# A change to a kernel

A Trainium2 kernel in raw Bass. Each change is traced through the code before it is run; then its result is given, and at the end why.

## The inputs

From the reference program:

~~~python
kernel_name = 'mk_adaln_d1_jaxref_r4_e1a56e'
~~~

The reference program's inputs, by name, type and shape:

~~~text
L0_attn_x: float32 [4, 2048, 256]
L0_attn_w_qkv: float32 [256, 768]
L0_attn_w_proj: float32 [256, 256]
L0_attn_b_proj: float32 [256]
L0_ffn_gate_w: float32 [8, 256]
L0_ffn_w_gate: float32 [8, 256, 352]
L0_ffn_w_up: float32 [8, 256, 352]
L0_ffn_w_down: float32 [8, 352, 256]
L0_ffn_sw_gate: float32 [256, 704]
L0_ffn_sw_up: float32 [256, 704]
L0_ffn_sw_down: float32 [704, 256]
L0_c: float32 [4, 256]
L0_wmod: float32 [256, 1536]
~~~

## The kernel

This version passes the check below. Parts that the changes do not touch are left out, as marked.

~~~python
from contextlib import ExitStack
import numpy as np
import concourse.bass as bass
from concourse import mybir
F32 = mybir.dt.float32
BF16 = mybir.dt.bfloat16
U32 = mybir.dt.uint32
ALU = mybir.AluOpType
ACT = mybir.ActivationFunctionType
AX = mybir.AxisListType
ds = bass.ds
P = 128
B, S, D = 4, 2048, 256
DC = D // P
H, HD = 16, 16
HALF = HD // 2
ST = 512
TPS = ST // P
SPB = S // ST
NT = S // P
HG = 4
GROUPS = B * H // HG
GPB = H // HG
# ... lines 24 to 27 left out
E, F, FS = 8, 352, 704
EPS = 1e-5
# ... lines 30 to 37 left out
TOPK = 2
NST = B * SPB
REGION = B * S + ST
# ... lines 41 to 49 left out
def block_kernel(nc, x, w_qkv, w_proj, b_proj, gate_w, w_gate, w_up, w_down, sw_gate, sw_up, sw_down,
# ... lines 51 to 65 left out
    o_dram = nc.dram_tensor("attn_out", (GROUPS * S, HG * HD), F32, kind="Internal").ap()
    x1_dram = nc.dram_tensor("x_mid", (B * S, D), F32, kind="Internal").ap()
    h2_dram = nc.dram_tensor("h2_t", (B * SPB * P, DC * ST), F32, kind="Internal").ap()
    rows_dram = nc.dram_tensor("expert_rows", (E * REGION, D), F32, kind="Internal").ap()
    made_dram = nc.dram_tensor("expert_made", (NB * ST, D), F32, kind="Internal").ap()
    with ExitStack() as whole:
        def keep(name, shape, dt):
            return whole.enter_context(nc.sbuf_tensor(name, shape, dt))
        C = dict(
            ident=keep("ident", [P, P], F32), ident_b=keep("ident_b", [P, P], BF16),
# ... lines 76 to 91 left out
def stand_alone(eng, held):
    eng.sem_inc(held, 1)
def setup_stage(nc, C, ident_dram, cond, wmod, gate_w):
    with ExitStack() as ctx:
        def sb(name, shape, dt=F32):
            return ctx.enter_context(nc.sbuf_tensor(name, shape, dt))
        def sem(name):
            return ctx.enter_context(nc.semaphore(name))
# ... lines 100 to 121 left out
        ident, ident_b, mod_t = C["ident"], C["ident_b"], C["mod_t"]
# ... lines 123 to 125 left out
        def _(sp):
            sp.dma_start(c_row[:, :], cond).then_inc(loaded, 16)
            sp.dma_start(ident[:, :], ident_dram).then_inc(loaded, 16)
# ... lines 129 to 131 left out
        def _(act):
            act.wait_ge(loaded, 16 * loads)
            act.activation(c_exp[:, :], c_row[:, :], ACT.Exp, scale=-1.0).then_inc(exp_done, 1)
        @block.vector
        def _(v):
            v.wait_ge(exp_done, 1)
            v.tensor_scalar(c_den[:, :], c_exp[:, :], 1.0, None, ALU.add).then_inc(dve, 1)
# ... lines 139 to 147 left out
            v.tensor_copy(c_rep[:, :, :], c_t[:, :, :].rearrange("p c b -> p (c b)").unsqueeze(2)
                          .to_broadcast([P, DC * B, P])).then_inc(c_t_done, 1)
# ... lines 150 to 168 left out
            v.tensor_copy(C["sb"][:, :, :], ps_g[:, :, 0, :])
# ... lines 170 to 194 left out
def qkv_stage(nc, C, x_flat, w_qkv, cos_dram, sin_dram, qk_dram, v_dram):
    QK = 2 * D
    QC = QK // P
    NST = B * SPB
    with ExitStack() as ctx:
        def sb(name, shape, dt=F32):
            return ctx.enter_context(nc.sbuf_tensor(name, shape, dt))
        def ps(name, shape, dt=F32):
            return ctx.enter_context(nc.psum_tensor(name, shape, dt))
        def sem(name):
            return ctx.enter_context(nc.semaphore(name))
        ident, mod_t = C["ident"], C["mod_t"]
# ... lines 207 to 209 left out
        x_in = sb("x_in", [P, 2, TPS, D])
        stats = sb("stats", [P, TPS, 6])
        mv = sb("mv", [P, TPS, 2])
        var = sb("var", [P, TPS])
        rstd = sb("rstd", [P, TPS])
        power = sb("power", [P, TPS])
# ... lines 216 to 227 left out
        held = sem("p1_held")
# ... lines 229 to 232 left out
        stat_done = sem("p1_stat")
        dve_own = sem("p1_dve_own")
        pool_own = sem("p1_pool_own")
        rstd_done = sem("p1_rstd")
# ... lines 237 to 243 left out
        turned = sem("p1_turned")
# ... lines 245 to 253 left out
        def _(sp):
            def load(u, slot, turn):
                sp.wait_ge(x_read, u + 1)
                sp.dma_start(x_in[:, slot, :, :], x_flat[ds(u * ST, ST), :].rearrange("(t p) d -> p t d", p=P)) \
                    .then_inc(x_loaded[slot], 16)
            def body(b, last_batch):
                for s in range(SPB):
# ... lines 261 to 265 left out
                    for hg in range(GPB):
                        row = b * (GPB * S) + (hg * S + s * ST)
# ... lines 268 to 289 left out
            for slot in range(2):
                sp.wait_ge(qk_stored[slot], 16 * QK_DMAS * (NST // 2 + 1))
                sp.wait_ge(v_stored[slot], 16 * V_DMAS * (NST // 2 + 1))
        @block.gpsimd
        def _(pool):
            pool.memset(v_out[:, :, :, :, :].rearrange("p a t h w -> p (a t h w)"), 0.0).then_inc(pool_own, 1)
            pool.wait_ge(pool_own, 1)
            pool.memset(v_out[:, :, :, :, HD:HD + 1].rearrange("p a t h w -> p (a t h) w"), 1.0).then_inc(const_init, 1)
            pool.memset(power[:, :], -0.5).then_inc(pool_own, 1)
            pool.wait_ge(pool_own, 2)
            pool.sem_inc(sum_done, 2)
            pool.sem_inc(part3, 2)
            def rstds(u):
                pool.wait_ge(stat_done, u + 1)
                stand_alone(pool, held)
                pool.tensor_scalar(var[:, :], mv[:, :, 1], EPS, None, ALU.add).then_inc(pool_own, 1)
                pool.wait_ge(pool_own, u + 3)
                pool.tensor_tensor(rstd[:, :], var[:, :], power[:, :], ALU.pow).then_inc(rstd_done, 1)
            def add(u, t):
                n = u * TPS + t
                pool.wait_ge(rope_done, n + 1 + 2)
                pool.wait_ge(turned, n + 1)
                pool.tensor_tensor(qk[:, t % 2, :], rot_c[:, t % 2, :], rot_s[:, t % 2, :], ALU.add).then_inc(sum_done, 1)
            def third(u, t, slot):
                pool.wait_ge(part2, u * TPS + (t + 1))
                pool.tensor_tensor(parts[:, slot, 2, :, t * P:(t + 1) * P], rest[:, t % 2, :, :],
                                   parts[:, slot, 1, :, t * P:(t + 1) * P], ALU.subtract).then_inc(part3, 1)
            def body(b, last_batch):
                for s in range(SPB):
                    u = b * SPB + s
                    add(u, 0)
                    if not (last_batch and s == SPB - 1):
                        rstds(u + 1)
                    add(u, 1)
                    third(u, 0, s % 2)
                    add(u, 2)
                    third(u, 1, s % 2)
                    add(u, 3)
                    third(u, 2, s % 2)
                    third(u, 3, s % 2)
# ... lines 330 to 334 left out
        def _(v):
# ... lines 336 to 338 left out
            def stat(u, slot, turn):
                v.wait_ge(x_loaded[slot], turn * 16)
# ... lines 341 to 347 left out
                last.then_inc(stat_done, 1)
            def normalise(u, slot):
                v.wait_ge(rstd_done, u + 1)
                for t in range(TPS):
                    ins = v.tensor_scalar(xn[:, slot, t, :], x_in[:, slot, t, :], mv[:, t, 0:1], rstd[:, t:t + 1],
                                          ALU.subtract, ALU.mult)
                    ins.then_inc(xn_done, 1)
                v.wait_ge(xn_done, (u + 1) * TPS)
                v.sem_inc(x_read, 1)
# ... lines 357 to 370 left out
            def leave(u, t, slot):
# ... lines 372 to 374 left out
                v.tensor_tensor(rest[:, t % 2, :, :], ps_x[:, t % 2, :, :],
                                parts[:, slot, 0, :, t * P:(t + 1) * P], ALU.subtract).then_inc(rest_done, 1)
            def body(b, last_batch):
                for s in range(SPB):
                    u = b * SPB + s
                    more = not (last_batch and s == SPB - 1)
                    turn = b * 2 + ((s + 1) // 2 + 1)
# ... lines 382 to 400 left out
        def _(act):
# ... lines 402 to 410 left out
            def take_v(u, t, slot, turn):
                if t == 0:
                    act.wait_ge(v_stored[slot], turn * (16 * V_DMAS))
                act.wait_ge(qk_done, u * TPS + (t + 1))
                act.activation(v_out[:, slot, t, :, 0:HD],
                               ps_v[:, t % 2, 0:D].rearrange("p (h d) -> p h d", d=HD), ACT.Copy).then_inc(v_done, 1)
            def first(u, t, slot, turn):
                if t == 0:
                    act.wait_ge(qk_stored[slot], turn * (16 * QK_DMAS))
                act.wait_ge(turned, u * TPS + (t + 1 + 2))
# ... lines 421 to 426 left out
            def body(b, last_batch):
                for s in range(SPB):
                    u, slot = b * SPB + s, s % 2
                    turn = b * 2 + (s // 2 + 1)
# ... lines 431 to 450 left out
        def _(pe):
            pe.sem_inc(turned, 2)
# ... lines 453 to 473 left out
            def turn_qk(u, t):
# ... lines 475 to 479 left out
                last.then_inc(turned, 1)
            def body(b, last_batch):
                for s in range(SPB):
                    u = b * SPB + s
                    products(u, 0, s % 2)
                    products(u, 1, s % 2)
                    turn_qk(u, 0)
                    products(u, 2, s % 2)
                    turn_qk(u, 1)
                    products(u, 3, s % 2)
                    if not (last_batch and s == SPB - 1):
                        turn_h(u + 1, (s + 1) % 2)
                    turn_qk(u, 2)
                    turn_qk(u, 3)
# ... lines 494 to 498 left out
def attention_stage(nc, C, qk_dram, v_dram, o_dram):
    MROWS = 2
    NQ = SPB
# ... lines 502 to 520 left out
    with ExitStack() as ctx:
        def sb(name, shape, dt=F32):
            return ctx.enter_context(nc.sbuf_tensor(name, shape, dt))
        def ps(name, shape, dt=F32):
            return ctx.enter_context(nc.psum_tensor(name, shape, dt))
        def sem(name):
            return ctx.enter_context(nc.semaphore(name))
        ident, ident_b = C["ident"], C["ident_b"]
# ... lines 529 to 539 left out
        o_t = sb("o_t", [P, 2, ST])
# ... lines 541 to 544 left out
        ps_o = ps("ps_o", [P, ST])
        ps_t = ps("ps_t", [P, TPS, P])
        held = sem("p2_held")
        init = sem("p2_init")
        pool_own = sem("p2_pool_own")
# ... lines 550 to 556 left out
        max_own = sem("p2_max_own")
# ... lines 558 to 567 left out
        def _(sp):
# ... lines 569 to 587 left out
            def store_o(g, k):
                sp.wait_ge(o_done, g * NQ + (k + 1 + 1))
                row = g * S + (NQ - 1 - k) * ST
# ... lines 591 to 593 left out
            def body(it, par, loads, maxima):
                g = it * 2 + par
                store_max(g, par, 1)
                for k in range(NQ):
                    if k == 2 and maxima:
                        store_max(g + 1, 1 - par, 0)
                    if loads:
                        sp.wait_ge(scored, g * STEPS + 2 * (LAST_OF[k] + 1))
                        load_region(g + 2, par, NQ - 1 - k)
                    store_o(g, k)
                if loads:
                    sp.wait_ge(pv_done, g * NPOS + (NPOS + PSLOTS))
                    load_v(g + 2, par)
# ... lines 607 to 621 left out
        def _(pool):
            pool.memset(mask_qk[:, :], 0.0).then_inc(pool_own, 1)
            pool.memset(mask_kq[:, :], 0.0).then_inc(pool_own, 1)
            pool.memset(piece_rest[:, :, :].rearrange("p n k -> p (n k)"), LOWEST).then_inc(init, 1)
            pool.wait_ge(pool_own, 2)
# ... lines 627 to 633 left out
        def _(act):
            act.sem_inc(exp_done, 2)
            act.sem_inc(o_copied, 1)
            def copy_o(g, k):
                act.wait_ge(pv_done, g * NPOS + (LAST_OF[k] + 1 + PSLOTS))
                act.wait_ge(o_turned, g * NQ + (k + 1))
                act.activation(o_t[:, k % 2, :], ps_o[:, :], ACT.Copy).then_inc(o_copied, 1)
            with act.Fori(0, GROUPS) as g:
                for u, (qt, kc) in enumerate(POSITIONS):
                    j = max(0, kc - TPS * qt)
                    for pair in range(2):
# ... lines 645 to 647 left out
                        act.activation(probs[:, u % PSLOTS, 2 * pair:2 * pair + 2, j * P:ST],
                                       ps_s[:, pair, :, j * P:ST], ACT.Exp, scale=SCALE).then_inc(exp_done, 1)
# ... lines 650 to 653 left out
        def _(v):
# ... lines 655 to 657 left out
            def piece(gm, what, count):
# ... lines 659 to 663 left out
                v.tensor_reduce(dst, ps_m[:, count_slot[0], 0:w], AX.X, ALU.max).then_inc(m_taken, 1)
            count_slot = [0]
            def negate(gm, l, count):
                v.wait_ge(m_taken, count + 2)
                v.tensor_reduce(nmax[l][:, :], (piece_late, piece_rest)[l][:, :, :], AX.X, ALU.max, negate=True) \
                    .then_inc(max_own, 1)
            def cut(gm, l, count, slot):
# ... lines 671 to 674 left out
                v.tensor_tensor(low[0:n, l, :], ps_m[0:n, slot, 0:P], top[0:n, l, :], ALU.subtract).then_inc(max_cut, 1)
# ... lines 676 to 701 left out
            def body(it, par, maxima):
                g = it * 2 + par
                base = g * NITEM + (NITEM - 1)
                stored = ((max_in[par][0], (it + 1) * (16 * MAX_DMAS)),
                          (max_in[1 - par][1], (it + 1) * (16 * MAX_DMAS)))
                for u in range(NPOS):
                    for i in items_at(u):
                        if maxima or i == 0:
                            item(g + 1, i, base, stored)
                    if u - 3 in LAST_OF:
                        divide(g, LAST_OF.index(u - 3))
                if maxima:
                    negate(g + 1, 1, base + NITEM)
                divide(g, NQ - 1)
# ... lines 716 to 724 left out
        def _(pe):
# ... lines 726 to 728 left out
            def item(gm, i, base, slot, turn):
# ... lines 730 to 732 left out
                if isinstance(what, str):
                    l = 1 if what == "turn rest" else 0
                    pe.wait_ge(max_own, (gm - l) * 2 + (l + 1))
                    stand_alone(pe, held)
                    pe.transpose(ps_m[0:COUNT[l][0], bank, 0:P], nmax[l][:, :], ident[:, :]).then_inc(m_done, 1)
                    return
                kt, qi, h = what
                if i == 1 or ITEMS[i - 1][0] != kt:
                    pe.wait_ge(qk_in[slot][kt], turn * (16 * LOADS))
# ... lines 742 to 763 left out
            def values(g, u, slot, pair):
# ... lines 765 to 769 left out
                for h in (2 * pair, 2 * pair + 1):
                    last = pe.matmul(ps_o[h * VW:(h + 1) * VW, j * P:ST], vs[:, slot, kc, h * VW:(h + 1) * VW],
# ... lines 772 to 775 left out
            def turn_o(g, k):
                pe.wait_ge(o_copied, g * NQ + (k + 1 + 1))
                pe.wait_ge(o_done, g * NQ + (k + 1))
                for t in range(TPS):
                    last = pe.transpose(ps_t[:, t, :], o_t[:, k % 2, t * P:(t + 1) * P], ident[:, :])
                last.then_inc(o_turned, 1)
            def body(it, par, maxima):
# ... lines 783 to 785 left out
                for u, (qt, kc) in enumerate(POSITIONS):
# ... lines 787 to 792 left out
                    for step in range(4):
                        if step < 2:
                            scores(g, u, par, step)
                        elif u > 0:
                            values(g, u - 1, par, step - 2)
                        for i in todo[len(todo) * step // 4:len(todo) * (step + 1) // 4]:
# ... lines 799 to 804 left out
            for i in range(1, NITEM):
                item(0, i, -1, 0, 1)
            with pe.Fori(0, GROUPS // 2 - 1) as it:
                body(it, 0, True)
                body(it, 1, True)
            body(GROUPS // 2 - 1, 0, True)
# ... lines 811 to 816 stand in the diff
        def ps(name, shape, dt=F32):
            return ctx.enter_context(nc.psum_tensor(name, shape, dt))
        def sem(name):
            return ctx.enter_context(nc.semaphore(name))
        ident, ga, gate_t, sb_row, cb_row = (C[k] for k in ("ident", "ga", "gate_t", "sb", "cb"))
        count = C["count"]
        wp = sb("wp", [P, DC, D])
        bp = sb("bp", [P, D])
        bga = sb("bga", [P, B, D])
        iota = sb("iota", [P, TPS, E])
        o_in = sb("o_in", [P, 2, TPS, D])
        x_in = sb("x_in3", [P, 2, TPS, D])
        o_t = sb("o_t3", [P, 2, DC, ST])
        y = sb("y", [P, 2, TPS, D])
        xb = sb("xb", [P, 2, TPS, D])
        x1 = sb("x1", [P, 2, TPS, D])
        stats = sb("stats3", [P, TPS, 6])
        mv = sb("mv3", [P, TPS, 2])
        var = sb("var3", [P, TPS])
        power = sb("power3", [P, TPS])
# ... lines 837 to 843 stand in the diff
        ex = sb("ex", [P, TPS, E])
        z = sb("z", [P, TPS])
        rz = sb("rz", [P, TPS])
        sc = sb("sc", [P, TPS, E])
        best = sb("best", [P, TPS, 8])
        which = sb("which", [P, TPS, 8], U32)
# ... lines 850 to 853 left out
        hit = sb("hit", [P, TOPK, TPS, E])
        chosen = sb("chosen", [P, TPS, E], BF16)
        strict = sb("strict", [P, P], BF16)
        ones = sb("ones", [P, P], BF16)
        place = sb("place", [P, TPS, E])
        placed = sb("placed", [P, TOPK, TPS, E])
# ... lines 860 to 866 stand in the diff
        ps_l = ps("ps_l", [P, 1, TPS, E])
        ps_rank = ps("ps_rank", [P, TPS + 1, E])
        ps_r, ps_all = ps_rank[:, 0:TPS, :], ps_rank[:, TPS, :]
        held = sem("p3_held")
        consts = sem("p3_consts")
        in_done = [sem(f"p3_in{i}") for i in range(2)]
        o_read = sem("p3_o_read")
        xb_done = sem("p3_xb")
        ot_done = sem("p3_ot")
        ot_read = sem("p3_ot_read")
        y_done = sem("p3_y")
        x1_done = sem("p3_x1")
        x1_read = sem("p3_x1_read")
        dve_own = sem("p3_dve_own")
        stat_done = sem("p3_stat")
        pool_own = sem("p3_pool_own")
        rstd_done = sem("p3_rstd")
        turned = sem("p3_turned")
        h2_done = sem("p3_h2")
# ... lines 886 to 891 stand in the diff
        rows_done = sem("p3_rows")
        chosen_done = sem("p3_chosen")
        ranked = sem("p3_ranked")
        late_own = sem("p3_late_own")
        at_done = sem("p3_at")
        scattered = sem("p3_scattered")
        rows_out = sem("p3_rows_out")
# ... lines 899 to 905 stand in the diff
        def _(sp):
# ... lines 907 to 942 stand in the diff
        @block.gpsimd
        def _(pool):
            pool.memset(power[:, :], -0.5).then_inc(pool_own, 1)
            pool.wait_ge(pool_own, 1)
            pool.wait_ge(consts, 48)
            for b in range(B):
                last = pool.tensor_tensor(bga[:, b, :], ga[:, b, :], bp[:, :], ALU.mult)
# ... lines 950 to 1026 stand in the diff
            v.sem_inc(x1_read, 2)
            v.sem_inc(at_done, 1)
# ... lines 1029 to 1039 stand in the diff
                last.then_inc(dve_own, 1)
                v.wait_ge(dve_own, u + 1)
                stand_alone(v, held)
# ... lines 1043 to 1048 stand in the diff
                                           ALU.subtract, ALU.mult)
                last.then_inc(x1_read, 1)
                v.wait_ge(x1_read, u + 1 + 2)
                v.tensor_tensor(scaled[:, :, :], xn[:, :, :], cb_row[:, ds(b, 1), :].to_broadcast([P, TPS, D]),
# ... lines 1053 to 1061 stand in the diff
                    ins.then_inc(late_own, 1)
                    v.wait_ge(late_own, u * LATE + n[0])
                v.wait_ge(ranked, u + 1)
                v.tensor_copy(totals[:, :], ps_all[:, :])
                step(v.tensor_tensor(place[:, :, :], ps_r, count[:, :].unsqueeze(1).to_broadcast([P, TPS, E]), ALU.add))
                for i in range(TOPK):
                    last = v.tensor_tensor(placed[:, i, :, :], hit[:, i, :, :], place[:, :, :], ALU.mult)
                step(last)
                v.tensor_tensor(count[:, :], totals[:, :], count[:, :], ALU.add)
                step(v.tensor_reduce(rank[:, :, :], placed[:, :, :, :], AX.X, ALU.add))
                v.tensor_copy(C["rank"][:, ds(u * TOPK, TOPK), :], rank[:, :, :])
                v.tensor_copy(C["which"][:, ds(u * TOPK, TOPK), :],
                              which_f[:, :, 0:TOPK].rearrange("p t i -> p i t"))
# ... lines 1075 to 1091 stand in the diff
                step(v.tensor_tensor(sc[:, :, :], ex[:, :, :], wide(rz[:, :]), ALU.mult))
                stand_alone(v, held)
                for t in range(TPS):
                    last = v.max(best[:, t, :], sc[:, t, :])
                step(last)
                stand_alone(v, held)
                for t in range(TPS):
                    last = v.max_index(which[:, t, :], best[:, t, :], sc[:, t, :])
                step(last)
                step(v.tensor_copy(which_f[:, :, :], which[:, :, :]))
                step(v.tensor_tensor(s2[:, :], best[:, :, 0], best[:, :, 1], ALU.add))
                step(v.tensor_scalar(s2[:, :], s2[:, :], 1e-20, None, ALU.add))
                step(v.reciprocal(r2[:, :], s2[:, :]))
                v.scalar_tensor_tensor(w2[:, :, :], best[:, :, 0:2], ROUTE_SCALE, wide(r2[:, :], 2), ALU.mult, ALU.mult)
                for i in range(TOPK):
                    last = v.tensor_tensor(hit[:, i, :, :], iota[:, :, :], wide(which_f[:, :, i]), ALU.is_equal)
                step(last)
# ... lines 1109 to 1130 stand in the diff
            pe.sem_inc(ot_read, 1)
            def front(u, slot, turn):
                pe.wait_ge(in_done[slot], turn * (16 * IN_DMAS))
                pe.wait_ge(ot_done, u * DC + DC)
                for c in range(DC):
                    for t in range(TPS):
                        last = pe.transpose(ps_o[:, c, t * P:(t + 1) * P], o_in[:, slot, t, c * P:(c + 1) * P], ident[:, :])
                last.then_inc(o_read, 1)
                pe.wait_ge(ot_done, u * DC + (DC + 2))
                pe.wait_ge(y_done, u + 1)
                for t in range(TPS):
                    for c in range(DC):
# ... lines 1143 to 1154 stand in the diff
                    for c in range(DC):
                        last = pe.matmul(ps_l[:, 0, t, :], h2[:, slot, c, t * P:(t + 1) * P], gate_t[:, c, :],
                                         start=(c == 0), stop=(c == DC - 1))
                last.then_inc(logits, 1)
            def ranks(u):
                pe.wait_ge(chosen_done, u + 1)
                pe.wait_ge(at_done, u + 1)
                for t in range(TPS + 1):
                    terms = [(ones, before) for before in range(t)] + ([(strict, t)] if t < TPS else [])
                    for i, (lhs, tile) in enumerate(terms):
# ... lines 1165 to 1186 stand in the diff
    full = F // P
    WDMAS = 2 * DC + 2
    with ExitStack() as ctx:
        def sb(name, shape, dt=F32):
            return ctx.enter_context(nc.sbuf_tensor(name, shape, dt))
        def ps(name, shape, dt=F32):
            return ctx.enter_context(nc.psum_tensor(name, shape, dt))
        def sem(name):
            return ctx.enter_context(nc.semaphore(name))
        ident, count = C["ident"], C["count"]
# ... lines 1197 to 1207 left out
        plan = sb("plan", [P, 2, NB], U32)
        pad_f = sb("pad_f", [P, E])
        pad_at = sb("pad_at", [P, E], U32)
        mine = sb("mine", [P, NST * TOPK * TPS, E])
        made_f = sb("made_f", [P, NST * TOPK * TPS])
# ... lines 1213 to 1230 left out
        x_in = [sem(f"p4_x_in{i}") for i in range(2)]
# ... lines 1232 to 1242 left out
        def _(sp):
# ... lines 1244 to 1248 left out
            for e in range(E):
                row = sp.value_load(pad_at[0:1, e:e + 1], min_val=0, max_val=E * REGION - ST)
                sp.dma_start(rows_dram[ds(row, ST), :].rearrange("(t p) d -> p t d", p=P), zeros[:, :, :]) \
# ... lines 1252 to 1254 left out
            def load(j, slot, reused):
                row = sp.value_load(plan[0:1, 0, ds(j, 1)], min_val=0, max_val=E * REGION - ST)
                e = sp.value_load(plan[0:1, 1, ds(j, 1)], min_val=0, max_val=E - 1)
# ... lines 1258 to 1269 left out
                sp.dma_start(x_r[:, slot, :, :], rows_dram[ds(row, ST), :].rearrange("(t p) d -> p t d", p=P)) \
                    .then_inc(x_in[slot], 16)
            def body(it, slots, last):
                for slot in slots:
                    j = it * 2 + slot
                    if not last:
                        load(j + 1, 1 - slot, True)
                    sp.wait_ge(made_done, j + 2)
                    sp.dma_start(made_dram[ds(j * ST, ST), :].rearrange("(t p) d -> p t d", p=P), made[:, slot, :, :]) \
                        .then_inc(made_stored[slot], 16)
# ... lines 1280 to 1290 left out
        def _(act):
            act.sem_inc(silu_done, 2)
            act.sem_inc(xt_done, DC)
            def copy_x(j, slot):
                for c in range(DC):
                    act.wait_ge(x_turned, j * DC + (c + 1 + DC))
                    act.activation(x_t[:, slot, c, :], ps_x[:, c, :], ACT.Copy).then_inc(xt_done, 1)
            def body(it, slots, last):
                for slot in slots:
                    j = it * 2 + slot
                    for i, (f, m) in enumerate(CHUNKS):
                        half = (slot + i) % 2
                        act.wait_ge(gu_done, j * NC + (i + 1))
                        act.wait_ge(hid_done, j * NC + (i + 1))
                        act.activation(act_g[0:m, half, :], ps_g[0:m, half, :], ACT.Silu).then_inc(silu_done, 1)
                        if i == 1 and not last:
                            copy_x(j + 1, 1 - slot)
# ... lines 1308 to 1312 left out
        def _(v):
# ... lines 1314 to 1316 left out
            def step(ins):
                n[0] += 1
                ins.then_inc(step_done, 1)
                v.wait_ge(step_done, n[0])
# ... lines 1321 to 1353 left out
            def body(it, slots):
                for slot in slots:
                    j = it * 2 + slot
                    for i, (f, m) in enumerate(CHUNKS):
                        half = (slot + i) % 2
                        v.wait_ge(silu_done, j * NC + (i + 1 + 2))
                        v.wait_ge(down_done, j * NC + (i + 1))
                        v.tensor_tensor(hid[0:m, i, :], act_g[0:m, half, :], ps_u[0:m, half, :], ALU.mult) \
                            .then_inc(hid_done, 1)
                    v.wait_ge(down_done, j * NC + 2 * NC)
                    v.wait_ge(made_stored[slot], it * 16 + 16)
                    v.tensor_copy(made[:, slot, :, :], ps_d[:, :, :]).then_inc(made_done, 1)
# ... lines 1366 to 1369 left out
        def _(pe):
            pe.sem_inc(x_turned, DC)
            pe.sem_inc(down_done, NC)
            def turn(j, slot, turn_no):
                pe.wait_ge(x_in[slot], turn_no * 16)
# ... lines 1375 to 1401 left out
            def body(it, slots, last):
                for slot in slots:
                    j = it * 2 + slot
                    for i in range(NC):
                        up(j, i, slot, it + 1)
                        if i > 0:
                            down(j, i - 1, slot)
                        if i == 1 and not last:
                            turn(j + 1, 1 - slot, it + (1 + slot))
                    down(j, NC - 1, slot)
# ... lines 1412 to 1415 left out
def shared_stage(nc, C, h2_dram, x1_dram, made_dram, sw_gate, sw_up, sw_down, out_flat):
# ... lines 1417 to 1421 left out
    with ExitStack() as ctx:
        def sb(name, shape, dt=F32):
            return ctx.enter_context(nc.sbuf_tensor(name, shape, dt))
        def ps(name, shape, dt=F32):
            return ctx.enter_context(nc.psum_tensor(name, shape, dt))
        def sem(name):
            return ctx.enter_context(nc.semaphore(name))
# ... lines 1429 to 1432 left out
        h2 = sb("h2_5", [P, 2, DC, ST])
        x1 = sb("x1_5", [P, 2, TPS, D])
# ... lines 1435 to 1448 left out
        held = sem("p5_held")
        w_in = sem("p5_weights")
        in_done = [sem(f"p5_in{i}") for i in range(2)]
# ... lines 1452 to 1469 left out
        def _(sp):
# ... lines 1471 to 1474 left out
            def load(u, slot):
                sp.wait_ge(h2_read, u + 1)
                sp.wait_ge(out_done, u + 1)
                sp.dma_start(h2[:, slot, :, :].rearrange("p c t -> p (c t)"), h2_dram[ds(u * P, P), :]) \
                    .then_inc(in_done[slot], 16)
                sp.dma_start(x1[:, slot, :, :], x1_dram[ds(u * ST, ST), :].rearrange("(t p) d -> p t d", p=P)) \
                    .then_inc(in_done[slot], 16)
            def body(it, last):
                for slot in range(2):
                    u = it * 2 + slot
                    if not (last and slot):
                        load(u + 1, 1 - slot)
                    sp.wait_ge(out_done, u + 1 + 2)
                    sp.dma_start(out_flat[ds(u * ST, ST), :].rearrange("(t p) d -> p t d", p=P), y_out[:, :, :]) \
                        .then_inc(stored, 16)
# ... lines 1490 to 1494 left out
            sp.wait_ge(stored, 16 * (NST + 1))
        @block.gpsimd
        def _(pool):
            pool.sem_inc(out_done, 2)
            def gather(u, slot):
                pool.wait_ge(got_used, u + 1)
                stand_alone(pool, held)
                pool.tensor_copy(at_now[:, slot, :].rearrange("p (i t) -> p i t", i=TOPK),
                                 made_at[:, ds(u * TOPK, TOPK), :]).then_inc(at_copied, 1)
# ... lines 1504 to 1509 left out
            def body(it, last):
                for slot in range(2):
                    u = it * 2 + slot
                    if not (last and slot):
                        gather(u + 1, 1 - slot)
                    pool.wait_ge(in_done[slot], it * 32 + 32)
                    pool.wait_ge(gated_done, u + 1 + 1)
                    pool.wait_ge(stored, u * 16 + 16)
                    pool.tensor_tensor(y_out[:, :, :], gated[:, :, :], x1[:, slot, :, :], ALU.add).then_inc(out_done, 1)
# ... lines 1519 to 1533 left out
        def _(v):
# ... lines 1535 to 1550 left out
            with v.Fori(0, NST // 2) as it:
# ... lines 1552 to 1554 left out
                v.tensor_copy(gb_now[:, :], gb[:, ds(it, 1), :].rearrange("p o d -> p (o d)")).then_inc(now, 1)
                v.wait_ge(now, it + 1)
                for slot in range(2):
# ... lines 1558 to 1568 left out
                    v.tensor_tensor(total[:, :, :], ps_d[:, slot, :, :], mix[:, :, :], ALU.add).then_inc(summed, 1)
# ... lines 1570 to 1574 left out
        def _(pe):
# ... lines 1576 to 1599 left out
            with pe.Fori(0, NST // 2) as it:
                for slot in range(2):
                    u = it * 2 + slot
                    pe.wait_ge(in_done[slot], it * 32 + 32)
# ... lines 1604 to 1625 left out
~~~

## The check

Each version is built for the chip and then run in the instruction-level simulator with its race detector on. The run must end, and the outputs must be finite and agree with the reference within bounds. A version can fail by a data race, a semaphore race, a deadlock, NaN or inf, wrong values, a read of memory that it has not written, or a refusal by the build. The simulator fills memory that was never written with NaN and refuses most reads of bytes that still belong to an earlier tile. The race detector takes semaphore waits and drains, with what follows from them, as order. Queue order serves between TensorE's matmuls and transposes, except in the row-tile case below; on another engine it does not order a compute instruction's write after an earlier compute instruction's read, whatever the distance. It also counts as data races, when nothing orders them, two engines on one PSUM bank and 32-partition quadrant, reads included; two matmuls from different row tiles of one tiling mode into one bank and quadrant; and two Pool instructions in which different Q7 cores both read or both write the same 16 partitions, the cores being counted from each operand's start partition. A wait on an engine's compute instruction covers its earlier compute instructions. Most reads of SBUF or PSUM bytes last written under another tensor's name are refused, padding included.

## Change 1, to the kernel above

~~~diff
--- before.py
+++ after.py
@@ -811,6 +811,18 @@
             body(GROUPS // 2 - 1, 1, False)
 def middle_stage(nc, C, o_dram, x_flat, w_proj, b_proj, iota_dram, x1_dram, h2_dram,
                  rows_dram):
+    FIRST, LAST = -3, NST
+    RSLOTS = 4
+    def steps_of(run, engine):
+        def within(u):
+            return lambda k: 0 <= u + k < NST
+        for u in range(FIRST, SPB):
+            run(u // SPB, u % SPB, within(u))
+        with engine.Fori(1, B - 1) as b:
+            for s in range(SPB):
+                run(b, s, lambda k: True)
+        for u in range((B - 1) * SPB, LAST + 1):
+            run(u // SPB, u % SPB, within(u))
     with ExitStack() as ctx:
         def sb(name, shape, dt=F32):
             return ctx.enter_context(nc.sbuf_tensor(name, shape, dt))
@@ -837,7 +849,7 @@
         rstd = sb("rstd3", [P, TPS])
         xn = sb("xn3", [P, TPS, D])
         scaled = sb("scaled", [P, TPS, D])
-        rows = sb("rows", [P, 2, TPS, D])
+        rows = sb("rows", [P, RSLOTS, TPS, D])
         h2 = sb("h2", [P, 2, DC, ST])
         lg = sb("lg", [P, TPS, E])
         lmax = sb("lmax", [P, TPS])
@@ -860,7 +872,7 @@
         rank = sb("rank", [P, TOPK, TPS])
         totals = sb("totals", [P, E])
         at_f = sb("at_f", [P, TOPK, TPS])
-        at = sb("at", [P, 2, TOPK * TPS], U32)
+        at = sb("at", [P, RSLOTS, TOPK * TPS], U32)
         ps_o = ps("ps_o3", [P, DC, ST])
         ps_p = ps("ps_p", [P, TPS, D])
         ps_h = ps("ps_h", [P, DC, ST])
@@ -886,6 +898,7 @@
         logits = sem("p3_logits")
         lmax_done = sem("p3_lmax")
         ex_done = sem("p3_ex")
+        max_own = sem("p3_max")
         route = sem("p3_route")
         init = sem("p3_init")
         scale_done = sem("p3_scale")
@@ -899,7 +912,7 @@
         x1_stored = [sem(f"p3_x1_stored{i}") for i in range(2)]
         h2_stored = [sem(f"p3_h2_stored{i}") for i in range(2)]
         IN_DMAS = 1 + GPB
-        ROUTE = 12
+        ROUTE = 11
         LATE = 4
         block = ctx.enter_context(nc.Block())
         @block.sync
@@ -907,36 +920,31 @@
             sp.dma_start(wp[:, :, :], w_proj.rearrange("(c p) n -> p c n", p=P)).then_inc(consts, 16)
             sp.dma_start(bp[:, :], b_proj.rearrange("(o d) -> o d", o=1).to_broadcast([P, D])).then_inc(consts, 16)
             sp.dma_start(iota[:, :, :], iota_dram).then_inc(consts, 16)
-            def load(u, slot, row):
+            def load(u, slot, b, part):
                 sp.wait_ge(o_read, u + 1)
                 sp.wait_ge(xb_done, u + 1)
                 for hg in range(GPB):
                     sp.dma_start(o_in[:, slot, :, hg * HG * HD:(hg + 1) * HG * HD],
-                                 o_dram[ds(row + hg * S, ST), :].rearrange("(t p) d -> p t d", p=P)) \
-                        .then_inc(in_done[slot], 16)
+                                 o_dram[ds(b * (GPB * S) + (hg * S + part * ST), ST), :]
+                                 .rearrange("(t p) d -> p t d", p=P)).then_inc(in_done[slot], 16)
                 sp.dma_start(x_in[:, slot, :, :], x_flat[ds(u * ST, ST), :].rearrange("(t p) d -> p t d", p=P)) \
                     .then_inc(in_done[slot], 16)
-            def store(u, slot):
-                sp.wait_ge(x1_done, u + 1)
-                sp.dma_start(x1_dram[ds(u * ST, ST), :].rearrange("(t p) d -> p t d", p=P), x1[:, slot, :, :]) \
-                    .then_inc(x1_stored[slot], 16)
-                sp.wait_ge(h2_done, u * DC + (DC + 2))
-                sp.dma_start(h2_dram[ds(u * P, P), :], h2[:, slot, :, :].rearrange("p c t -> p (c t)")) \
-                    .then_inc(h2_stored[slot], 16)
-            def body(b, last_batch):
-                for s in range(SPB):
-                    u = b * SPB + s
-                    if not (last_batch and s == SPB - 1):
-                        row = b * (GPB * S) + (GPB * S if s == SPB - 1 else (s + 1) * ST)
-                        load(u + 1, (s + 1) % 2, row)
-                    store(u, s % 2)
+            def run(b, s, has):
+                u = b * SPB + s
+                if has(3):
+                    load(u + 3, (s + 1) % 2, b + (s + 3) // SPB, (s + 3) % SPB)
+                if has(2):
+                    sp.wait_ge(x1_done, u + 3)
+                    sp.dma_start(x1_dram[ds((u + 2) * ST, ST), :].rearrange("(t p) d -> p t d", p=P), x1[:, s % 2, :, :]) \
+                        .then_inc(x1_stored[s % 2], 16)
+                if has(1):
+                    sp.wait_ge(h2_done, u * DC + (2 * DC + 2))
+                    sp.dma_start(h2_dram[ds((u + 1) * P, P), :], h2[:, (s + 1) % 2, :, :].rearrange("p c t -> p (c t)")) \
+                        .then_inc(h2_stored[(s + 1) % 2], 16)
             for slot in range(2):
                 sp.sem_inc(x1_stored[slot], 16)
                 sp.sem_inc(h2_stored[slot], 16)
-            load(0, 0, 0)
-            with sp.Fori(0, B - 1) as b:
-                body(b, False)
-            body(B - 1, True)
+            steps_of(run, sp)
             for slot in range(2):
                 sp.wait_ge(x1_stored[slot], 16 * (NST // 2 + 1))
                 sp.wait_ge(h2_stored[slot], 16 * (NST // 2 + 1))
@@ -950,77 +958,67 @@
             last.then_inc(pool_own, 1)
             pool.wait_ge(pool_own, 2)
             pool.sem_inc(xb_done, 2)
-            pool.sem_inc(rows_out, 2)
+            pool.sem_inc(rows_out, RSLOTS)
             pool.memset(count[:, :], 0.0).then_inc(init, 1)
             pool.memset(ones[:, :], 1.0).then_inc(init, 1)
             pool.memset(strict[:, :], 1.0).then_inc(init, 1)
             pool.wait_ge(init, 3)
             pool.affine_select(out=strict[:, :], in_=strict[:, :], compare_op=ALU.is_ge, fill=0.0, base=-1,
                                pattern=[[1, P]], channel_multiplier=-1).then_inc(init, 1)
-            def scatter(u, slot):
+            def scatter(u, rslot):
                 pool.wait_ge(at_done, u + 2)
                 stand_alone(pool, held)
                 for j in range(TOPK * TPS):
-                    pool.indirect_dma_start(rows_dram, bass.IndirectOffsetOnAxis(at[:, slot, j:j + 1], 0),
-                                            rows[:, slot, j % TPS, :], None).then_inc(scattered, 16)
+                    pool.indirect_dma_start(rows_dram, bass.IndirectOffsetOnAxis(at[:, rslot, j:j + 1], 0),
+                                            rows[:, rslot, j % TPS, :], None).then_inc(scattered, 16)
                 pool.wait_ge(scattered, u * (16 * TOPK * TPS) + 16 * TOPK * TPS)
                 pool.sem_inc(rows_out, 1)
-            def front(u, slot, turn, b):
-                pool.wait_ge(in_done[slot], turn * (16 * IN_DMAS))
-                stand_alone(pool, held)
-                pool.tensor_tensor(xb[:, slot, :, :], x_in[:, slot, :, :], bga[:, ds(b, 1), :].to_broadcast([P, TPS, D]),
-                                   ALU.add).then_inc(xb_done, 1)
-                pool.wait_ge(xb_done, u + 1 + 2)
-                pool.wait_ge(y_done, u + 1 + 1)
-                pool.wait_ge(x1_stored[slot], turn * 16)
-                pool.wait_ge(x1_read, u + 1)
-                pool.tensor_tensor(x1[:, slot, :, :], y[:, slot, :, :], xb[:, slot, :, :], ALU.add).then_inc(x1_done, 1)
-            def back(u, slot):
-                pool.wait_ge(stat_done, u + 1)
-                stand_alone(pool, held)
-                pool.tensor_scalar(var[:, :], mv[:, :, 1], EPS, None, ALU.add).then_inc(pool_own, 1)
-                pool.wait_ge(pool_own, u + 3)
-                pool.tensor_tensor(rstd[:, :], var[:, :], power[:, :], ALU.pow).then_inc(rstd_done, 1)
-            def body(b, first_batch, last_batch):
-                for s in range(SPB):
-                    u = b * SPB + s
-                    if not (last_batch and s == SPB - 1):
-                        front(u + 1, (s + 1) % 2, b * 2 + ((s + 1) // 2 + 1), b + 1 if s == SPB - 1 else b)
-                    back(u, s % 2)
-                    if not (first_batch and s == 0):
-                        scatter(u - 1, (s + 1) % 2)
-            front(0, 0, 1, 0)
-            body(0, True, False)
-            with pool.Fori(1, B - 1) as b:
-                body(b, False, False)
-            body(B - 1, False, True)
-            scatter(NST - 1, (NST - 1) % 2)
+            def run(b, s, has):
+                u = b * SPB + s
+                slot = s % 2
+                turn = b * 2 + (s // 2 + 2)
+                if has(2):
+                    pool.wait_ge(in_done[slot], turn * (16 * IN_DMAS))
+                    stand_alone(pool, held)
+                    pool.tensor_tensor(xb[:, slot, :, :], x_in[:, slot, :, :],
+                                       bga[:, ds(b + (s + 2) // SPB, 1), :].to_broadcast([P, TPS, D]), ALU.add) \
+                        .then_inc(xb_done, 1)
+                if has(1):
+                    pool.wait_ge(stat_done, u + 2)
+                    stand_alone(pool, held)
+                    pool.tensor_scalar(var[:, :], mv[:, :, 1], EPS, None, ALU.add).then_inc(pool_own, 1)
+                    pool.wait_ge(pool_own, u + 4)
+                    pool.tensor_tensor(rstd[:, :], var[:, :], power[:, :], ALU.pow).then_inc(rstd_done, 1)
+                if has(2):
+                    pool.wait_ge(xb_done, u + 3 + 2)
+                    pool.wait_ge(y_done, u + 3 + 1)
+                    pool.wait_ge(x1_stored[slot], turn * 16)
+                    pool.wait_ge(x1_read, u + 3)
+                    pool.tensor_tensor(x1[:, slot, :, :], y[:, slot, :, :], xb[:, slot, :, :], ALU.add) \
+                        .then_inc(x1_done, 1)
+                if has(-1):
+                    scatter(u - 1, (s - 1) % RSLOTS)
+            steps_of(run, pool)
         @block.scalar
         def _(act):
             act.sem_inc(ot_done, 2)
             act.sem_inc(h2_done, 2)
-            def front(u, slot):
-                act.wait_ge(ot_read, u + 1)
-                act.wait_ge(o_read, u + 1 + 2)
-                for c in range(DC):
-                    act.activation(o_t[:, slot, c, :], ps_o[:, c, :], ACT.Copy).then_inc(ot_done, 1)
-            def back(u, slot, turn):
-                act.wait_ge(h2_stored[slot], turn * 16)
-                for c in range(DC):
-                    act.wait_ge(turned, u * DC + (c + 1))
-                    act.activation(h2[:, slot, c, :], ps_h[:, c, :], ACT.Copy).then_inc(h2_done, 1)
-                act.wait_ge(lmax_done, u + 1)
-                act.activation(ex[:, :, :], lg[:, :, :], ACT.Exp).then_inc(ex_done, 1)
-            def body(b, last_batch):
-                for s in range(SPB):
-                    u = b * SPB + s
-                    if not (last_batch and s == SPB - 1):
-                        front(u + 1, (s + 1) % 2)
-                    back(u, s % 2, b * 2 + (s // 2 + 1))
-            front(0, 0)
-            with act.Fori(0, B - 1) as b:
-                body(b, False)
-            body(B - 1, True)
+            def run(b, s, has):
+                u = b * SPB + s
+                if has(2):
+                    act.wait_ge(ot_read, u + 3)
+                    act.wait_ge(o_read, u + 3 + 2)
+                    for c in range(DC):
+                        act.activation(o_t[:, s % 2, c, :], ps_o[:, c, :], ACT.Copy).then_inc(ot_done, 1)
+                if has(0):
+                    act.wait_ge(lmax_done, u + 1)
+                    act.activation(ex[:, :, :], lg[:, :, :], ACT.Exp).then_inc(ex_done, 1)
+                if has(1):
+                    act.wait_ge(h2_stored[(s + 1) % 2], b * 32 + (16 * ((s + 1) // 2) + 16))
+                    for c in range(DC):
+                        act.wait_ge(turned, u * DC + (c + 1 + DC))
+                        act.activation(h2[:, (s + 1) % 2, c, :], ps_h[:, c, :], ACT.Copy).then_inc(h2_done, 1)
+            steps_of(run, act)
         @block.vector
         def _(v):
             v.sem_inc(y_done, 1)
@@ -1029,11 +1027,11 @@
             v.wait_ge(init, 4)
             def wide(a, m=E):
                 return a.unsqueeze(2).to_broadcast([P, TPS, m])
-            def front(u, slot, b):
+            def project(u, slot, b):
                 v.wait_ge(ot_read, u + 1 + 1)
                 v.tensor_tensor(y[:, slot, :, :], ps_p[:, :, :], ga[:, ds(b, 1), :].to_broadcast([P, TPS, D]),
                                 ALU.mult).then_inc(y_done, 1)
-            def normalise(u, slot, b):
+            def statistics(u, slot):
                 v.wait_ge(x1_done, u + 1)
                 for t in range(TPS):
                     last = v.bn_stats(stats[:, t, :], x1[:, slot, t, :])
@@ -1043,6 +1041,7 @@
                 for t in range(TPS):
                     last = v.bn_aggr(mv[:, t, :], stats[:, t, :])
                 last.then_inc(stat_done, 1)
+            def normalise(u, slot, rslot, b):
                 v.wait_ge(rstd_done, u + 1)
                 for t in range(TPS):
                     last = v.tensor_scalar(xn[:, t, :], x1[:, slot, t, :], mv[:, t, 0:1], rstd[:, t:t + 1],
@@ -1053,9 +1052,9 @@
                                 ALU.mult).then_inc(scale_done, 1)
                 v.wait_ge(scale_done, u + 1)
                 v.wait_ge(rows_out, u + 1)
-                v.tensor_tensor(rows[:, slot, :, :], scaled[:, :, :], sb_row[:, ds(b, 1), :].to_broadcast([P, TPS, D]),
+                v.tensor_tensor(rows[:, rslot, :, :], scaled[:, :, :], sb_row[:, ds(b, 1), :].to_broadcast([P, TPS, D]),
                                 ALU.add).then_inc(rows_done, 1)
-            def locate(u, slot):
+            def locate(u, rslot):
                 n = [0]
                 def step(ins):
                     n[0] += 1
@@ -1075,17 +1074,19 @@
                 step(v.scalar_tensor_tensor(at_f[:, :, :], which_f[:, :, 0:TOPK].rearrange("p t i -> p i t"),
                                             float(REGION), rank[:, :, :], ALU.mult, ALU.add))
                 assert n[0] == LATE
-                v.tensor_copy(at[:, slot, :], at_f[:, :, :].rearrange("p i t -> p (i t)")).then_inc(at_done, 1)
+                v.tensor_copy(at[:, rslot, :], at_f[:, :, :].rearrange("p i t -> p (i t)")).then_inc(at_done, 1)
                 v.wait_ge(at_done, u + 2)
-            def route_tokens(u, slot):
+            def less_maximum(u):
+                v.wait_ge(logits, u + 1)
+                v.tensor_reduce(lmax[:, :], ps_l[:, 0, :, :], AX.X, ALU.max).then_inc(max_own, 1)
+                v.wait_ge(max_own, u + 1)
+                v.tensor_tensor(lg[:, :, :], ps_l[:, 0, :, :], wide(lmax[:, :]), ALU.subtract).then_inc(lmax_done, 1)
+            def choose(u):
                 n = [0]
                 def step(ins):
                     n[0] += 1
                     ins.then_inc(route, 1)
                     v.wait_ge(route, u * ROUTE + n[0])
-                v.wait_ge(logits, u + 1)
-                step(v.tensor_reduce(lmax[:, :], ps_l[:, 0, :, :], AX.X, ALU.max))
-                v.tensor_tensor(lg[:, :, :], ps_l[:, 0, :, :], wide(lmax[:, :]), ALU.subtract).then_inc(lmax_done, 1)
                 v.wait_ge(ex_done, u + 1)
                 step(v.tensor_reduce(z[:, :], ex[:, :, :], AX.X, ALU.add))
                 step(v.reciprocal(rz[:, :], z[:, :]))
@@ -1109,22 +1110,22 @@
                 step(v.tensor_copy(C["weight"][:, ds(u * TPS, TPS), :], w2[:, :, :]))
                 v.tensor_tensor(chosen[:, :, :], hit[:, 0, :, :], hit[:, 1, :, :], ALU.add).then_inc(chosen_done, 1)
                 assert n[0] == ROUTE
-            def body(b, first_batch, last_batch):
-                for s in range(SPB):
-                    u = b * SPB + s
-                    if not (last_batch and s == SPB - 1):
-                        front(u + 1, (s + 1) % 2, b + 1 if s == SPB - 1 else b)
-                    normalise(u, s % 2, b)
-                    if not (first_batch and s == 0):
-                        locate(u - 1, (s + 1) % 2)
-                    route_tokens(u, s % 2)
+            def run(b, s, has):
+                u = b * SPB + s
+                if has(2):
+                    project(u + 2, s % 2, b + (s + 2) // SPB)
+                if has(1):
+                    statistics(u + 1, (s + 1) % 2)
+                if has(-1):
+                    locate(u - 1, (s - 1) % RSLOTS)
+                if has(0):
+                    less_maximum(u)
+                if has(1):
+                    normalise(u + 1, (s + 1) % 2, (s + 1) % RSLOTS, b + (s + 1) // SPB)
+                if has(0):
+                    choose(u)
             v.wait_ge(consts, 48)
-            front(0, 0, 0)
-            body(0, True, False)
-            with v.Fori(1, B - 1) as b:
-                body(b, False, False)
-            body(B - 1, False, True)
-            locate(NST - 1, (NST - 1) % 2)
+            steps_of(run, v)
         @block.tensor
         def _(pe):
             pe.sem_inc(o_read, 2)
@@ -1143,12 +1144,12 @@
                         last = pe.matmul(ps_p[:, t, :], o_t[:, slot, c, t * P:(t + 1) * P], wp[:, c, :],
                                          start=(c == 0), stop=(c == DC - 1))
                 last.then_inc(ot_read, 1)
-            def back(u, slot):
+            def back(u, slot, rslot):
                 pe.wait_ge(rows_done, u + 1)
                 pe.wait_ge(h2_done, u * DC + DC)
                 for c in range(DC):
                     for t in range(TPS):
-                        last = pe.transpose(ps_h[:, c, t * P:(t + 1) * P], rows[:, slot, t, c * P:(c + 1) * P], ident[:, :])
+                        last = pe.transpose(ps_h[:, c, t * P:(t + 1) * P], rows[:, rslot, t, c * P:(c + 1) * P], ident[:, :])
                     last.then_inc(turned, 1)
                 pe.wait_ge(h2_done, u * DC + (DC + 2))
                 for t in range(TPS):
@@ -1165,22 +1166,17 @@
                         last = pe.matmul(ps_rank[:, t, :], lhs[:, :], chosen[:, tile, :], start=(i == 0),
                                          stop=(i == len(terms) - 1))
                 last.then_inc(ranked, 1)
-            def body(b, first_batch, last_batch):
-                for s in range(SPB):
-                    u = b * SPB + s
-                    if not (last_batch and s == SPB - 1):
-                        front(u + 1, (s + 1) % 2, b * 2 + ((s + 1) // 2 + 1))
-                    if not (first_batch and s == 0):
-                        ranks(u - 1)
-                    back(u, s % 2)
+            def run(b, s, has):
+                u = b * SPB + s
+                if has(2):
+                    front(u + 2, s % 2, b * 2 + (s // 2 + 2))
+                if has(-1):
+                    ranks(u - 1)
+                if has(1):
+                    back(u + 1, (s + 1) % 2, (s + 1) % RSLOTS)
             pe.wait_ge(consts, 48)
             pe.wait_ge(init, 4)
-            front(0, 0, 1)
-            body(0, True, False)
-            with pe.Fori(1, B - 1) as b:
-                body(b, False, False)
-            body(B - 1, False, True)
-            ranks(NST - 1)
+            steps_of(run, pe)
 def expert_stage(nc, C, rows_dram, made_dram, steps_dram, plan_dram, w_gate, w_up, w_down):
     CHUNKS = [(f, min(P, F - f)) for f in range(0, F, P)]
     NC = len(CHUNKS)
~~~

### Trace

1. Hunks in order:
- `steps_of` is added, with FIRST=-3, LAST=16, RSLOTS=4: one schedule of `run(b, s, has)` for all engines.
- `rows` goes from 2 to 4 slots, and `at` from 2 to 4 slots.
- Semaphore `p3_max` is added; ROUTE goes from 12 to 11.
- SP: `load` takes `b, part`; `run` does load(u+3), x1 store(u+2), h2 store(u+1).
- Pool: `rows_out` is seeded with 4; `run` does xb(u+2), var/rstd(u+1), x1(u+2), scatter(u-1).
- ACT: o_t(u+2), ex(u), h2(u+1).
- Vector: `project`, `statistics`, `locate`, `less_maximum`, `normalise`, `choose` on tiles u+2, u+1, u-1, u, u+1, u.
- PE: front(u+2), ranks(u-1), back(u+1), with an `rslot` for `rows`.

2. Schedule coverage. SPB=4, NST=16, B=4. The prologue is u=-3..3, the Fori has b=1,2 (u=4..11), and the tail is u=12..16. In the Fori u-1≥3 and u+3≤14, so `lambda k: True` is exact. At u=-3, b=-1 and s=1: load(0) has b+(4//4)=0, part 0, slot 0. At u=16, b=4 and s=0: only has(-1) holds, giving tile 15 with slot (0-1)%4=3. Every tile 0..15 appears once per stage of work.

3. Slots. Tile u+1 uses `rows` slot (s+1)%4 and tile u-1 uses (s-1)%4; since SPB equals RSLOTS these equal tile mod 4. The two-slot parities (s+1)%2 for u+3 and u+1, s%2 for u+2, are right. The `o_dram` row b·8192 + hg·2048 + part·512 is group b·4+hg, part ST rows.

4. Wait values with the seeds.
- in_done: turn b·2+s//2+2 equals (u+2)//2+1; tile 0 (b=-1, s=2) gives 1.
- x1 store: `x1_done` ≥ u+3 is tile u+2.
- h2 store: u·2+6 is 2+2(u+2), tile u+1 complete.
- h2_stored for tile 0 (b=-1, s=3): -32+32+16=16, the seed; tile 2 (b=0, s=1): 32, the store of tile 0.
- turned: u·2+c+3 is tile u+1, chunk c.
- pool_own: u+4 is 2 plus u+2 increments.
- Pool `xb_done` u+5, `y_done` u+4 and ACT `o_read` u+5 are each seed plus tile u+2.

5. Can the loads overwrite inputs? load(u+3) waits `o_read` and `xb_done` ≥ u+4, that is, both readers of tile u+1 in that slot. The same waits keep a later load's increments from meeting an older in_done wait.

6. Does Pool's xb(u+2) write while x1(u) still reads xb? Same-engine order does not serve here. At step u-1 Pool waited `stat_done` ≥ u+1, and statistics(u) waited `x1_done` ≥ u+1. Ordered; for u=0 step -1 waited for stat of tile 0.

7. var, rstd, mv, stats. The var(u+1) write follows `stat_done` ≥ u+2. statistics(u+1) comes on Vector after normalise(u), which waited `rstd_done` for tile u and then its own `x1_read`. So the old reads of var, rstd and mv are finished. The bn_stats rewrite comes after normalise(u)'s `rstd_done` wait, which implies `stat_done` for tile u.

8. x1 and y. x1(u+2) waits `x1_read` ≥ u+3 = 2+(u+1), so normalise(u) is done with that slot, and x1_stored for the store of tile u. project(u+2) writes y without a Pool wait of its own, but statistics(u), one step before, waited `x1_done` ≥ u+1, which covers Pool's read of y(u).

9. rows, four slots. normalise(u+1) waits `rows_out` ≥ u+2; with seed 4 that is scatter(u-3), the previous tenant. PE's old transposes back(u-3) precede logits(u-3), waited for by `less_maximum(u-3)`. The `at` slot: locate(u-1) needs scatter(u-5) over; normalise(u) already waited `rows_out` ≥ u+1, meaning scatter(u-4). scatter's `at_done` ≥ tile+2 also covers rows_done of that tile, an earlier Vector instruction.

10. scaled. normalise(u+1) rewrites `scaled` while the add into `rows` of tile u might read it? `less_maximum(u)` lies between and waits logits(u), which follows PE's `rows_done` wait. Closed. xn is freed by the `scale_done` wait.

11. ps_l is written by back(u+1) earlier relative to routing. Is its read for tile u over? back(u+1) waits `rows_done` ≥ u+2, incremented by normalise(u+1), issued after `less_maximum(u)`; a wait on a compute instruction covers the earlier compute instructions on its engine. Both reads of ps_l are done.

12. ps_l and ps_rank in one bank? ps_o, ps_p and ps_h fill 4 KiB, two banks, each. The old back(u) wrote ps_l with nothing ordering it against locate(u-1) reading ps_rank. The Trainium skill makes such a meeting in one bank an error, so the passing version rests on separate banks; their shapes are unchanged.

13. Other PSUM. ps_h: back(u+1) waits `h2_done` ≥ 2(u+1)+2, tile u copied. ps_o and ps_p keep `ot_done` and `y_done`. ranks(u-1) waits `at_done` ≥ u = 1+(u-1), locate(u-2) done. o_t: ACT waits `ot_read` ≥ u+3, front(u+1) done, so tile u's matmuls are past.

14. Softmax buffers. `less_maximum(u)` rewrites lmax and lg after choose(u-1) waited `ex_done` ≥ u. ex(u) is written after `lmax_done`, which follows choose(u-1)'s reads. h2: the turned wait for back(u+1) covers the older back(u-1) matmuls on PE, whose matmuls finish in order. hit, which_f and chosen are rewritten by choose(u) after locate(u-1), which waited `ranked` and finally `at_done`.

15. Does ROUTE=11 hold? z, rz, sc, best, which, which_f, s2, s2, r2, hit, weight: 11. The moved reduce counts in max_own, u+1 each, waited before lmax is read. LATE stays 4.

16. Deadlock, step u with step u-1 complete. ACT o_t(u+2) needs PE's transposes, first on PE. project(u+2) follows front(u+2). statistics(u+1) needs x1(u+1) from Pool step u-1. Pool rstd(u+1) follows that. locate(u-1) needs ranks(u-1), which needs only choose(u-1) and locate(u-2). less_maximum(u) has logits(u) from PE step u-1. normalise(u+1) then feeds back(u+1), which feeds ACT h2(u+1). ex(u) sits before h2(u+1) on ACT and needs only lmax(u). No cycle. At u=-1, rstd(0) comes before x1(1) on Pool, and x1(0) was made at -2. At u=14..16 the absent parts leave no wait without its increment.

17. Space and legality. rows grows 8 KiB and at 64 bytes per partition; the stage's large buffers come to about 90 KiB of roughly 208 KiB usable. No instruction changes engine, and Pool still touches no PSUM. The final SP waits, 16·9 per slot, match 8 stores plus seed.

18. No fault was found. The riskiest access is back(u+1)'s write of ps_l against `less_maximum(u)`, closed by `pe.wait_ge(rows_done, u + 1)` called with u+1. The forecast is that the version passes; what remains is error in long counting.

Verdict before the run: it passes the check (chance of passing: 88 in 100).

### Result

The version passed the check.

## Why change 1 passed

A near version failed with a data race:

~~~text
RaceCondition: Single-core race (core 0)
WRITE(at) without proper synchronization with prior op READ(at) that updates p3_scattered to 1680, but this WRITE only waited on p3_scattered >= 1664.
Prior Instruction I-11581 :  PL DMACopy out=[dt.float32@expert_rows_set:[[256, 69632], [1, 256]]] in=[dt.float32@rows_set+1024:[[4096, 128], [1, 256]], dt.uint32@at_set+8:[[16, 128], [1, 1]], R[Pool_last_index_11579]] queue=qPoolDynamic mode=Copy oob_is_err=True cce_op=AluOpType.bypass single_packet=False ant_dge_precooked=False  update:S[p3_scattered]+=16
[cut]
~~~

From that version to this one:

~~~diff
--- before.py
+++ after.py
@@ -873,5 +873,5 @@
         totals = sb("totals", [P, E])
         at_f = sb("at_f", [P, TOPK, TPS])
-        at = sb("at", [P, 2, TOPK * TPS], U32)
+        at = sb("at", [P, RSLOTS, TOPK * TPS], U32)
         ps_o = ps("ps_o3", [P, DC, ST])
         ps_p = ps("ps_p", [P, TPS, D])
@@ -966,9 +966,9 @@
             pool.affine_select(out=strict[:, :], in_=strict[:, :], compare_op=ALU.is_ge, fill=0.0, base=-1,
                                pattern=[[1, P]], channel_multiplier=-1).then_inc(init, 1)
-            def scatter(u, slot, rslot):
+            def scatter(u, rslot):
                 pool.wait_ge(at_done, u + 2)
                 stand_alone(pool, held)
                 for j in range(TOPK * TPS):
-                    pool.indirect_dma_start(rows_dram, bass.IndirectOffsetOnAxis(at[:, slot, j:j + 1], 0),
+                    pool.indirect_dma_start(rows_dram, bass.IndirectOffsetOnAxis(at[:, rslot, j:j + 1], 0),
                                             rows[:, rslot, j % TPS, :], None).then_inc(scattered, 16)
                 pool.wait_ge(scattered, u * (16 * TOPK * TPS) + 16 * TOPK * TPS)
@@ -998,5 +998,5 @@
                         .then_inc(x1_done, 1)
                 if has(-1):
-                    scatter(u - 1, (s - 1) % 2, (s - 1) % RSLOTS)
+                    scatter(u - 1, (s - 1) % RSLOTS)
             steps_of(run, pool)
         @block.scalar
@@ -1055,5 +1055,5 @@
                 v.tensor_tensor(rows[:, rslot, :, :], scaled[:, :, :], sb_row[:, ds(b, 1), :].to_broadcast([P, TPS, D]),
                                 ALU.add).then_inc(rows_done, 1)
-            def locate(u, slot):
+            def locate(u, rslot):
                 n = [0]
                 def step(ins):
@@ -1075,5 +1075,5 @@
                                             float(REGION), rank[:, :, :], ALU.mult, ALU.add))
                 assert n[0] == LATE
-                v.tensor_copy(at[:, slot, :], at_f[:, :, :].rearrange("p i t -> p (i t)")).then_inc(at_done, 1)
+                v.tensor_copy(at[:, rslot, :], at_f[:, :, :].rearrange("p i t -> p (i t)")).then_inc(at_done, 1)
                 v.wait_ge(at_done, u + 2)
             def less_maximum(u):
@@ -1118,5 +1118,5 @@
                     statistics(u + 1, (s + 1) % 2)
                 if has(-1):
-                    locate(u - 1, (s - 1) % 2)
+                    locate(u - 1, (s - 1) % RSLOTS)
                 if has(0):
                     less_maximum(u)
~~~

The tightest place is `at` in the last run. At u=16 only `has(-1)` holds, so `locate(15)` follows no `normalise(16)`. The last waits on Pool in front of it belong to `normalise(15)`. `v.wait_ge(rows_out, u + 1)` asks for 16, and with the seed of `RSLOTS` that means scatters 0..11. With four slots `locate(15)` reuses slot 3, last read by `scatter(11)`, so it is covered.

In the near version `at` had two slots, and slot 1 was last read by `scatter(13)`. The strongest wait there was `rstd_done` for tile 15, which Pool makes in step 14, after `scatter(12)` was waited for in step 13. Each tile adds 8·16=128, so 13 tiles give the message's 1664, and 1680 is the first DMA of `scatter(13)`: `at_set+8` is slot 1, j=0. In the earlier steps the `rstd_done` wait of `normalise(u)` covers `scatter(u-3)`, enough for two slots, so the tail is where it breaks.

In the old kernel two waits of `normalise(15)` covered `scatter(13)`: `rows_out`, seeded with 2, so that 16 meant scatters 0..13, and `rstd_done` for tile 15, which Pool then made after `scatter(13)`. The deciding rule is the message's: here the write must be ordered after the DMA's full increment, by semaphore waits or drains and what follows from them. A skill page agrees that only the full count means a DMA has finished.

On a chip. No chip run of this version is shown, and a pass in the simulator leaves that open.

The trace in hindsight. Step 9 decided it, closing the `at` reuse through the `rows_out` wait.

False there: "normalise(u) already waited `rows_out` ≥ u+1, meaning scatter(u-4)". At u=16 no `normalise(16)` runs; `normalise(15)` waited 16, meaning scatter 11, which is u-5 and exactly what is needed. The conclusion stands, with no tile to spare from that wait, and for this reuse the tail that broke the near version went unexamined.

Step 12 rests on indirect evidence: bank placement of `ps_l` and `ps_rank` is inferred from the earlier pass, not printed. The remaining recounts agree. The pass settles for the simulator the orders, the space and the absence of a deadlock.

To carry over. When a schedule is shifted and a seed raised to match more slots, recheck every other buffer whose reuse rests on that semaphore, and do it in the last trip, where a stage that held the covering wait no longer runs.
